# Two-layer graph network in raw Bass: completion wait between the edge-count accumulation and the degree computation, and the phases that follow

A Trainium2 kernel in raw Bass, reviewed for correctness before it was run.

## The reference

~~~python
import numpy as np
import jax
import jax.numpy as jnp
def _softmax(x, axis=-1):
    return jax.nn.softmax(x, axis=axis)
def _gelu(x):
    return jax.nn.gelu(x, approximate=True)
def _silu(x):
    return jax.nn.silu(x)
def _sigmoid(x):
    return jax.nn.sigmoid(x)
def _layernorm(x, axis=-1, eps=1e-05):
    m = jnp.mean(x, axis=axis, keepdims=True)
    v = jnp.var(x, axis=axis, keepdims=True)
    return (x - m) / jnp.sqrt(v + eps)
def _scatter_add(tgt, idx, src, axis=0):
    return tgt.at[idx].add(src)
def _segment_sum(src, seg, n):
    return jax.ops.segment_sum(src, seg, n)
kernel_name = 'mk_gnn_preln_d2_gnn_r8_4fd009'
def setup_inputs(seed: int=0):
    np.random.seed(seed)
    _w = jnp.asarray
    def _rec_inputs():
        import jax
        import jax.numpy as jnp
        _gk = jax.random.key(seed)
        x = -0.0002117 + 1 * jax.random.normal(jax.random.fold_in(_gk, 1), (1250, 512), jnp.float32)
        _s = jax.random.randint(jax.random.fold_in(_gk, 2), (20000,), 0, 1250, jnp.int32)
        _d = jax.random.randint(jax.random.fold_in(_gk, 3), (20000,), 0, 1250, jnp.int32)
        _loop = jnp.arange(1250, dtype=jnp.int32)
        src = jnp.concatenate([_s, _d, _loop])
        dst = jnp.concatenate([_d, _s, _loop])
        _o = jnp.argsort(dst, stable=True)
        src = src[_o]
        dst = dst[_o]
        edge_attr_512 = -8.16379e-05 + 0.999858 * jax.random.normal(jax.random.fold_in(_gk, 12), (41250, 512), jnp.float32)
        return (x, src, dst, edge_attr_512)
    x, src, dst, edge_attr_512 = _rec_inputs()
    def _L0_gnn_setup():
        import jax, jax.numpy as jnp
        import numpy as np
        N_NODES = 6250
        N_EDGES = 50000
        IN_DIM = 512
        OUT_DIM = 512
        key = jax.random.key(seed)
        k1, k2, k3, k4 = jax.random.split(key, 4)
        x = jax.random.normal(k1, (N_NODES, IN_DIM), dtype=jnp.float32)
        edge_index = jax.random.randint(k2, (2, N_EDGES), 0, N_NODES, dtype=jnp.int64)
        W = jax.random.normal(k3, (OUT_DIM, IN_DIM), dtype=jnp.float32) / np.sqrt(IN_DIM)
        b = jax.random.normal(k4, (OUT_DIM,), dtype=jnp.float32) * 0.01
        return {'x': x, 'edge_index': edge_index, 'W': W, 'b': b}
    _L0_gnn_all = _L0_gnn_setup()
    _L0_gnn_in = {k: v for k, v in _L0_gnn_all.items() if k in ('W', 'b')}
    del _L0_gnn_all
    def _L1_gnn_setup():
        import jax, jax.numpy as jnp
        import numpy as np
        N_NODES = 2500
        N_EDGES = 25000
        N_SEG = 16
        EXTENT = 32
        N_PATHS = 64
        OP_SIZE = N_SEG * EXTENT
        key = jax.random.key(seed)
        k1, k2, k3, k4, k5, k6 = jax.random.split(key, 6)
        x_nodes = jax.random.normal(k1, (N_NODES, OP_SIZE), dtype=jnp.float32)
        x_edges = jax.random.normal(k2, (N_EDGES, OP_SIZE), dtype=jnp.float32)
        path_coeffs = jax.random.normal(k3, (N_PATHS,), dtype=jnp.float32)
        src = jax.random.randint(k4, (N_EDGES,), 0, N_NODES, dtype=jnp.int64)
        dst = jax.random.randint(k5, (N_EDGES,), 0, N_NODES, dtype=jnp.int64)
        path_indices = jax.random.randint(k6, (N_PATHS, 3), 0, N_SEG, dtype=jnp.int64)
        return {'x_nodes': x_nodes, 'x_edges': x_edges, 'path_coeffs': path_coeffs, 'src': src, 'dst': dst, 'path_indices': path_indices}
    _L1_gnn_all = _L1_gnn_setup()
    _L1_gnn_in = {k: v for k, v in _L1_gnn_all.items() if k in ('path_coeffs', 'path_indices')}
    del _L1_gnn_all
    return {'x': x, 'src': src, 'dst': dst, 'edge_attr_512': edge_attr_512, 'L0_gnn_W': _L0_gnn_in['W'], 'L0_gnn_b': _L0_gnn_in['b'], 'L1_gnn_path_coeffs': _L1_gnn_in['path_coeffs'], 'L1_gnn_path_indices': _L1_gnn_in['path_indices']}
def reference(x, src, dst, edge_attr_512, L0_gnn_W, L0_gnn_b, L1_gnn_path_coeffs, L1_gnn_path_indices):
    import jax
    import jax.numpy as jnp
    def _L0_gnn_ref(x, edge_index, W, b):
        import jax, jax.numpy as jnp
        import numpy as np
        N_NODES = 6250
        N_EDGES = 50000
        IN_DIM = 512
        OUT_DIM = 512
        n = x.shape[0]
        loops = jnp.arange(n, dtype=edge_index.dtype)
        row = jnp.concatenate([edge_index[0], loops])
        col = jnp.concatenate([edge_index[1], loops])
        deg = jax.ops.segment_sum(jnp.ones(row.shape[0], dtype=x.dtype), row, num_segments=n)
        dis = jax.lax.rsqrt(deg)
        norm = dis[row] * dis[col]
        h = x @ W.T + b
        out = jax.ops.segment_sum(norm[:, None] * h[row], col, num_segments=n)
        return jax.nn.relu(out)
    def _L1_gnn_ref(x_nodes, x_edges, path_coeffs, src, dst, path_indices):
        import jax, jax.numpy as jnp
        import numpy as np
        N_NODES = 2500
        N_EDGES = 25000
        N_SEG = 16
        EXTENT = 32
        N_PATHS = 64
        OP_SIZE = N_SEG * EXTENT
        n_nodes = x_nodes.shape[0]
        x1 = x_nodes[src].reshape(-1, N_SEG, EXTENT)
        x2 = x_edges.reshape(-1, N_SEG, EXTENT)
        i1, i2, i3 = (path_indices[:, 0], path_indices[:, 1], path_indices[:, 2])
        contrib = path_coeffs[None, :, None] * x1[:, i1, :] * x2[:, i2, :]
        edge_out = jnp.zeros((x2.shape[0], N_SEG, EXTENT), x_nodes.dtype).at[:, i3, :].add(contrib)
        out = jnp.zeros((n_nodes, OP_SIZE), x_nodes.dtype).at[dst].add(edge_out.reshape(-1, OP_SIZE))
        return out
    edge_index = jnp.stack([src, dst])
    h = jnp.maximum(_layernorm(x, axis=-1), 0.0)
    x = x + _L0_gnn_ref(h, edge_index, L0_gnn_W, L0_gnn_b)
    h = jnp.maximum(_layernorm(x, axis=-1), 0.0)
    x = x + _L1_gnn_ref(h, edge_attr_512, L1_gnn_path_coeffs, src, dst, L1_gnn_path_indices)
    return x
_drawn_inputs = setup_inputs
def setup_inputs(seed=0):
    import zlib
    import numpy as np
    out = dict(_drawn_inputs(seed))
    spreads = {}
    factors = {'L0_gnn_b': 7.841}
    for name, (base, spread) in spreads.items():
        noise = np.random.default_rng([zlib.crc32(name.encode()), seed]).standard_normal(out[name].shape)
        drawn = base * np.exp(spread * noise) if base else spread * noise
        out[name] = jnp.asarray(drawn.astype(out[name].dtype))
    for name, factor in factors.items():
        out[name] = (out[name] * factor).astype(out[name].dtype)
    return out
~~~

## The kernel before

This version failed with a data race:

~~~text
RaceCondition: Single-core race (core 0)
READ(q_mem) without proper synchronization with prior op WRITE(q_mem) which is DVE instruction #779, but this READ is only synchronized with DVE instructions through #778.
Prior Instruction I-1922 : DVE TensorTensor out=[dt.float32@q_mem_set:R[DVE_tmp_1925][[15360, 128], [1408, 4], [1, 128]]] in=[dt.float32@ps3_set:[[512, 128], [1, 512]], dt.float32@q_mem_set:R[DVE_tmp_1925][[15360, 128], [1408, 4], [1, 128]]] op=AluOpType.add 
Current Instruction I-1947 : DVE TensorReduce wait:S[hw_ready]>=10 out=[dt.float32@x1_mem_set+12492:[[15360, 128], [1, 10]]] in=[dt.float32@q_mem_set:[[15360, 128], [1408, 10], [1, 1408]]] op=AluOpType.add axis=AxisListType.X  update:S[g_ready]++1
~~~

~~~python
import concourse.bass as bass
from concourse import mybir
from contextlib import ExitStack
def gnn_layers_kernel(nc, x, src, dst, edge_attr, W, bias, coeffs, paths, out):
    fp32, bf16, fp16 = mybir.dt.float32, mybir.dt.bfloat16, mybir.dt.float16
    i32, i16, u32 = mybir.dt.int32, mybir.dt.int16, mybir.dt.uint32
    ALU, ACT, AX = mybir.AluOpType, mybir.ActivationFunctionType, mybir.AxisListType
    ds = bass.ds
    P = 128
    N, D = x.shape
    E = edge_attr.shape[0]
    NP = coeffs.shape[0]
    U = 32
    EPS = 1e-5
    C = -(-N // P)
    LAST = N - (C - 1) * P
    K = D // P
    T = 15
    TI = 2 * T
    ITEMS = -(-E // (P * TI))
    FULL = E // (P * T)
    TAIL = (E - FULL * P * T) // T
    assert FULL == 2 * ITEMS - 1 and FULL * P * T + TAIL * T == E
    COLS = ITEMS * TI
    WINDOWS = N // P + 2
    G = 4
    PG = NP // G
    TURN = 2 * G
    RING = 6
    CW = C * P
    AW = CW + P
    NOWHERE = 8192
    BANK = 512
    src_full = src[0:FULL * P * T].rearrange("(b p t) -> p b t", p=P, t=T)
    dst_full = dst[0:FULL * P * T].rearrange("(b p t) -> p b t", p=P, t=T)
    src_tail = src[FULL * P * T:E].rearrange("(p t) -> p t", t=T)
    dst_tail = dst[FULL * P * T:E].rearrange("(p t) -> p t", t=T)
    edge_full = edge_attr[0:FULL * P * T, :].rearrange("(b p t) d -> p b (t d)", p=P, t=T)
    edge_tail = edge_attr[FULL * P * T:E, :].rearrange("(p t) d -> p (t d)", t=T)
    h2_dram = nc.dram_tensor("h2_rows", (N, D), fp32).ap()
    ctx = ExitStack()
    with ctx:
        def sb(name, shape, dt):
            return ctx.enter_context(nc.sbuf_tensor(name, shape, dt))
        def sem(name):
            return ctx.enter_context(nc.semaphore(name))
        x1_mem = sb("x1_mem", [P, 2 * T * D], fp32)
        x2_mem = sb("x2_mem", [P, 2 * T * D], fp32)
        q_mem = sb("q_mem", [P, 2 * T * PG * U], fp32)
        hot_mem = sb("hot_mem", [P, 2 * T * P], fp32)
        x1 = [x1_mem[:, j * T * D:(j + 1) * T * D].rearrange("p (t d) -> p t d", d=D) for j in range(2)]
        x2 = [x2_mem[:, j * T * D:(j + 1) * T * D].rearrange("p (t d) -> p t d", d=D) for j in range(2)]
        q = [q_mem[:, s * T * PG * U:(s + 1) * T * PG * U].rearrange("p (t n u) -> p t n u", n=PG, u=U)
             for s in range(2)]
        hot = [hot_mem[:, j * T * P:(j + 1) * T * P].rearrange("p (t n) -> p t n", n=P) for j in range(2)]
        class Carve:
            def __init__(self, mem):
                self.mem, self.at = mem, 0
            def take(self, words):
                self.at += words
                return self.mem[:, self.at - words:self.at]
        in_x2, in_x1, in_q, in_hot = Carve(x2_mem), Carve(x1_mem), Carve(q_mem), Carve(hot_mem)
        h1T = in_x2.take(K * CW).rearrange("p (k n) -> p k n", k=K)
        w_rows = in_x2.take(K * D).rearrange("p (k n) -> p k n", k=K)
        wT = in_x2.take(K * D).rearrange("p (k n) -> p k n", k=K)
        h1 = in_x2.take(2 * D).rearrange("p (s n) -> p s n", s=2)
        src_hot = in_x2.take(RING * CW // 2).bitcast(bf16).rearrange("p (r n) -> p r n", r=RING)
        dst_hot = in_x2.take(RING * P // 2).bitcast(bf16).rearrange("p (r n) -> p r n", r=RING)
        iota_h = in_x2.take(CW // 2).bitcast(fp16)
        ident = in_x2.take(P)
        hw = in_x1.take(C * D).rearrange("p (c n) -> p c n", c=C)
        xs = in_x1.take(C * D).rearrange("p (c n) -> p c n", c=C)
        counts = in_x1.take(CW)
        src_f = in_x1.take(COLS)
        rel0 = in_x1.take(TI)
        bias_b = in_x1.take(D)
        stats = in_x1.take(C * 6).rearrange("p (c n) -> p c n", c=C)
        mv = in_x1.take(C * 2).rearrange("p (c n) -> p c n", c=C)
        rstd = in_x1.take(C)
        shift = in_x1.take(C)
        deg = in_x1.take(C)
        dis = in_x1.take(C)
        dst_i = in_x1.take(COLS).bitcast(i32)
        span = in_x1.take(2 * ITEMS)
        span_all = in_x1.take(2 * ITEMS)
        tmp_c = in_x1.take(COLS)
        countsT = in_q.take(C * AW).rearrange("p (c n) -> p c n", c=C)
        iota_i = hot_mem[:, 0:CW].bitcast(i32)
        y = in_hot.take(2 * D).rearrange("p (s n) -> p s n", s=2)
        h2 = in_hot.take(2 * D).rearrange("p (s n) -> p s n", s=2)
        stats2 = in_hot.take(6)
        mv2 = in_hot.take(2)
        rs2 = in_hot.take(2 * 2).rearrange("p (s n) -> p s n", s=2)
        dst_f = sb("dst_f", [P, COLS], fp32)
        src_i = sb("src_i", [P, COLS], i32)
        src_now = sb("src_now", [P, 2, T], i32)
        iota_f = sb("iota_f", [P, P], fp32)
        base_f = sb("base_f", [P, ITEMS], fp32)
        bases = sb("bases", [P, ITEMS, WINDOWS], fp32)
        meta = sb("meta", [P, 2 * ITEMS], i32)
        coef = sb("coef", [P, NP], fp32)
        path_i = sb("path_i", [1, NP * 3], i32)
        i12 = sb("i12", [1, NP, 2], i16)
        i3 = sb("i3", [1, NP], i16)
        rel1 = sb("rel1", [P, 2, T], fp32)
        S = sb("S", [P, 2, PG * U], fp32)
        acc = sb("acc", [P, D], fp32)
        ps = [ctx.enter_context(nc.psum_tensor(f"ps{i}", [P, BANK], fp32)) for i in range(8)]
        x_in, idx_in, w_in, small_in = sem("x_in"), sem("idx_in"), sem("w_in"), sem("small_in")
        pads_set, iota_done, ident_done = sem("pads_set"), sem("iota_done"), sem("ident_done")
        consts_ready, zeros_set, countsT_init = sem("consts_ready"), sem("zeros_set"), sem("countsT_init")
        span_ready, span_reduced, meta_ready = sem("span_ready"), sem("span_reduced"), sem("meta_ready")
        v_chain, a_chain, g_chain = sem("v_chain"), sem("a_chain"), sem("g_chain")
        var_ready, root_ready = sem("var_ready"), sem("root_ready")
        norm_ready, h1_ready, h1_transposed = sem("norm_ready"), sem("h1_ready"), sem("h1_transposed")
        h1T_ready, w_transposed, wT_ready = sem("h1T_ready"), sem("w_transposed"), sem("wT_ready")
        hw_summed, hw_ready = sem("hw_summed"), sem("hw_ready")
        hots_ready, hots_used = sem("hots_ready"), sem("hots_used")
        counts_saved = sem("counts_saved")
        counts_transposed, counts_added = sem("counts_transposed"), sem("counts_added")
        g_ready, agg_summed, y_ready = sem("g_ready"), sem("agg_summed"), sem("y_ready")
        xs_ready, h2_ready = sem("xs_ready"), sem("h2_ready")
        h2_stored, xs_stored, pad_stored = sem("h2_stored"), sem("xs_stored"), sem("pad_stored")
        x1_in = [sem(f"x1_in{j}") for j in range(2)]
        x2_in = [sem(f"x2_in{j}") for j in range(2)]
        multiplied, summed = sem("multiplied"), sem("summed")
        hot_ready, saved, s_free = sem("hot_ready"), sem("saved"), sem("s_free")
        idx_copied, out_added = sem("idx_copied"), sem("out_added")
        pool_steps = sem("pool_steps")
        def group(turn, s):
            return turn * TURN + TURN + s + 1
        def group_before(turn, s):
            return turn * TURN + s + 1
        def turns(eng, first, body):
            with eng.Fori(0, ITEMS) as item:
                one_item(eng, item, first, body)
        def one_item(eng, item, count, body):
            base = eng.value_load(meta[0:1, ds(item, 1)], min_val=0, max_val=N - 1)
            far = eng.value_load(meta[0:1, ds(item + ITEMS, 1)], min_val=0, max_val=N - 1)
            with eng.Fori(0, (far >> 7) + 1) as window:
                turn = eng.snap(count, min_val=0, max_val=ITEMS * WINDOWS - 1)
                body(item, window, turn, base)
                eng.reg_add(count, count, 1)
        def counter(eng, name):
            r = eng.alloc_register(name)
            eng.reg_mov(r, 0)
            return r
        block = ctx.enter_context(nc.Block())
        @block.sync
        def _(sp):
            sp.wait_ge(pads_set, 3)
            sp.dma_start(xs[:, 0:C - 1, :], x[0:(C - 1) * P, :].rearrange("(c p) d -> p c d", p=P)).then_inc(x_in, 16)
            sp.dma_start(xs[0:LAST, C - 1, :], x[(C - 1) * P:N, :]).then_inc(x_in, 16)
            sp.dma_start(w_rows, W.rearrange("(k p) d -> p k d", p=P)).then_inc(w_in, 16)
            sp.dma_start(bias_b, bias.rearrange("(a n) -> a n", a=1).broadcast_to([P, D])).then_inc(small_in, 16)
            sp.dma_start(coef[:, :], coeffs.rearrange("(a n) -> a n", a=1).broadcast_to([P, NP])).then_inc(small_in, 16)
            sp.dma_start(path_i[:, :], paths.rearrange("(a n) c -> a (n c)", a=1)).then_inc(small_in, 16)
            sp.wait_ge(meta_ready, 1)
            turn_count = counter(sp, "sp_turn")
            def load(j, turn, tail, b):
                sp.wait_ge(multiplied, group_before(turn, j * G + G - 1))
                if tail:
                    sp.dma_start(x2_mem[0:TAIL, j * T * D:(j + 1) * T * D], edge_tail).then_inc(x2_in[j], 16)
                else:
                    sp.dma_start(x2_mem[:, j * T * D:(j + 1) * T * D], edge_full[:, ds(b, 1), :].rearrange("p b n -> p (b n)")).then_inc(x2_in[j], 16)
            def body(item, window, turn, base):
                for j in range(2):
                    load(j, turn, False, item * 2 + j)
            def body_last(item, window, turn, base):
                load(0, turn, False, item * 2)
                load(1, turn, True, None)
            sp.wait_ge(g_ready, 1)
            with sp.Fori(0, ITEMS - 1) as item:
                one_item(sp, item, turn_count, body)
            one_item(sp, ITEMS - 1, turn_count, body_last)
        @block.gpsimd
        def _(pool):
            nc.gpsimd.memset(xs[96:P, C - 1, :], 0.0).then_inc(pads_set, 1)
            pool.wait_ge(pads_set, 1)
            nc.gpsimd.memset(dst_i, NOWHERE).then_inc(pads_set, 1)
            nc.gpsimd.memset(src_i[:, :], 0).then_inc(pads_set, 1)
            nc.gpsimd.iota(iota_i, pattern=[[1, CW]], base=0, channel_multiplier=0).then_inc(iota_done, 1)
            nc.gpsimd.memset(ident, 0.0).then_inc(g_chain, 1)
            pool.wait_ge(g_chain, 1)
            nc.gpsimd.affine_select(out=ident, in_=ident, compare_op=ALU.not_equal, fill=1.0, base=0,
                                    pattern=[[-1, P]], channel_multiplier=1).then_inc(ident_done, 1)
            nc.gpsimd.memset(acc[:, :], 0.0).then_inc(zeros_set, 1)
            nc.gpsimd.memset(counts, 0.0).then_inc(zeros_set, 1)
            pool.wait_ge(span_ready, 1)
            nc.gpsimd.partition_all_reduce(span_all, span, P, bass.bass_isa.ReduceOp.max).then_inc(span_reduced, 1)
            nc.gpsimd.memset(countsT, 0.0).then_inc(g_chain, 1)
            pool.wait_ge(g_chain, 2)
            pool.wait_ge(ident_done, 1)
            for c in range(C):
                nc.gpsimd.tensor_copy(countsT[:, c, c * P:(c + 1) * P], ident).then_inc(countsT_init, 1)
            pool.wait_ge(zeros_set, 1)
            pool.dma_start(out[N:N + P, :], acc[:, :]).then_inc(pad_stored, 16)
            pool.wait_ge(meta_ready, 1)
            pool.wait_ge(h2_stored, 16 * C)
            pool.wait_ge(xs_stored, 16 * C)
            pool.wait_ge(pad_stored, 16)
            pool.sem_inc(s_free, 2)
            turn_count = counter(pool, "pool_turn")
            row_reg = counter(pool, "pool_row")
            i3_regs = [pool.alloc_register(f"i3_{n}") for n in range(PG)]
            def mix(turn):
                pool.wait_ge(out_added, turn * 16)
                pool.sem_inc(pool_steps, 1)
                nc.gpsimd.memset(acc[:, :], 0.0).then_inc(g_chain, 1)
                for g in range(G):
                    pool.load(i3_regs, i3[0:1, g * PG:(g + 1) * PG])
                    pool.wait_ge(saved, turn * G + g + 1)
                    for n in range(PG):
                        to = pool.snap(i3_regs[n], min_val=0, max_val=D - U)
                        last = nc.gpsimd.tensor_tensor(acc[:, ds(to, U)], acc[:, ds(to, U)],
                                                       S[:, g % 2, n * U:(n + 1) * U], ALU.add)
                    last.then_inc(s_free, 1)
                pool.wait_ge(s_free, turn * G + G + 2)
                row = pool.snap(row_reg, min_val=0, max_val=N - 1)
                pool.dma_start(out[ds(row, P), :], acc[:, :], accum_op=ALU.add).then_inc(out_added, 16)
            def body(item, window, turn, base):
                for j in range(2):
                    pool.wait_ge(multiplied, group_before(turn, j * G + G - 1))
                    nc.gpsimd.tensor_copy(src_now[:, j, :], src_i[:, ds((item * 2 + j) * T, T)]).then_inc(idx_copied, 1)
                    pool.wait_ge(idx_copied, turn * 2 + j + 1)
                    pool.sem_inc(pool_steps, 1)
                    for t in range(T):
                        pool.indirect_dma_start(x1[j][:, t, :], None, h2_dram[:, :],
                                                bass.IndirectOffsetOnAxis(ap=src_now[:, j, t:t + 1].bitcast(u32), axis=0)
                                                ).then_inc(x1_in[j], 16)
                mix(turn)
                pool.reg_mov(row_reg, base + window * P)
            turns(pool, turn_count, body)
            mix(pool.snap(turn_count, min_val=1, max_val=ITEMS * WINDOWS))
            pool.wait_ge(out_added, pool.snap(turn_count, min_val=1, max_val=ITEMS * WINDOWS) * 16 + 16)
        @block.vector
        def _(dve):
            chain = [0]
            def link(ins):
                chain[0] += 1
                ins.then_inc(v_chain, 1)
                dve.wait_ge(v_chain, chain[0])
            dve.wait_ge(iota_done, 1)
            nc.vector.tensor_copy(iota_h, iota_i).then_inc(consts_ready, 1)
            nc.vector.tensor_copy(iota_f[:, :], iota_i[:, 0:P]).then_inc(consts_ready, 1)
            dve.wait_ge(idx_in, 64)
            nc.vector.tensor_copy(src_f, src_i[:, :])
            link(nc.vector.tensor_copy(dst_f[:, :], dst_i))
            link(nc.vector.tensor_scalar(tmp_c, dst_f[:, :], -1.0, None, ALU.mult))
            nc.vector.tensor_reduce(span[:, 0:ITEMS], tmp_c.rearrange("p (i t) -> p i t", t=TI), AX.X, ALU.max)
            link(nc.vector.tensor_scalar(dst_i.bitcast(fp32), dst_f[:, :], float(NOWHERE), None, ALU.is_lt))
            link(nc.vector.tensor_tensor(tmp_c, dst_i.bitcast(fp32), dst_f[:, :], ALU.mult))
            nc.vector.tensor_reduce(span[:, ITEMS:2 * ITEMS], tmp_c.rearrange("p (i t) -> p i t", t=TI), AX.X,
                                    ALU.max).then_inc(span_ready, 1)
            dve.wait_ge(span_reduced, 1)
            link(nc.vector.tensor_scalar(base_f[:, :], span_all[:, 0:ITEMS], -1.0, None, ALU.mult))
            for k in range(WINDOWS):
                nc.vector.tensor_scalar(bases[:, :, k], base_f[:, :], float(k * P), None, ALU.add)
            link(nc.vector.tensor_tensor(tmp_c[:, 0:ITEMS], span_all[:, ITEMS:2 * ITEMS], base_f[:, :], ALU.subtract))
            link(nc.vector.tensor_copy(meta[:, 0:ITEMS], base_f[:, :]))
            nc.vector.tensor_copy(meta[:, ITEMS:2 * ITEMS], tmp_c[:, 0:ITEMS]).then_inc(meta_ready, 1)
            dve.wait_ge(x_in, 32)
            for c in range(C):
                last = nc.vector.bn_stats(stats[:, c, :], xs[:, c, :])
            link(last)
            for c in range(C):
                last = nc.vector.bn_aggr(mv[:, c, :], stats[:, c, :])
            link(last)
            nc.vector.tensor_scalar(rstd, mv[:, :, 1], EPS, None, ALU.add).then_inc(var_ready, 1)
            dve.wait_ge(root_ready, 1)
            link(nc.vector.reciprocal(rstd, rstd))
            link(nc.vector.tensor_tensor(shift, mv[:, :, 0], rstd, ALU.mult))
            nc.vector.tensor_scalar(shift, shift, -1.0, None, ALU.mult).then_inc(norm_ready, 1)
            dve.wait_ge(small_in, 48)
            pv = path_i[:, :].rearrange("a (n c) -> a n c", c=3)
            nc.vector.tensor_scalar(i12[:, :, :], pv[:, :, 0:2], U, None, ALU.mult)
            link(nc.vector.tensor_scalar(i3[:, :], pv[:, :, 2], U, None, ALU.mult))
            for k in range(K):
                dve.wait_ge(w_transposed, k + 1)
                nc.vector.tensor_copy(wT[:, k, :], ps[2 + k % 2][:, :]).then_inc(wT_ready, 1)
            for c in range(C + 1):
                if c < C:
                    dve.wait_ge(h1_transposed, c + 1)
                    nc.vector.tensor_copy(h1T[:, :, c * P:(c + 1) * P],
                                          ps[c % 2][:, :].rearrange("p (k n) -> p k n", k=K)).then_inc(h1T_ready, 1)
                if c:
                    dve.wait_ge(hw_summed, c)
                    nc.vector.tensor_tensor(hw[:, c - 1, :], ps[4 + (c - 1) % 2][:, :], bias_b, ALU.add).then_inc(hw_ready, 1)
            dve.wait_ge(consts_ready, 2)
            dve.wait_ge(countsT_init, C)
            turn_count = counter(dve, "dve_turn0")
            row_reg = counter(dve, "dve_row")
            chained = chain[0]
            def add_counts(turn):
                dve.wait_ge(counts_transposed, turn + 1)
                row = dve.snap(row_reg, min_val=0, max_val=N - 1)
                for b in range(3):
                    n = min(4, C - 4 * b)
                    to = countsT[:, 4 * b:4 * b + n, ds(row, P)]
                    last = nc.vector.tensor_tensor(to, ps[3 + b][:, 0:n * P].rearrange("p (c n) -> p c n", n=P), to, ALU.add)
                last.then_inc(counts_added, 1)
            def count_body(item, window, turn, base):
                dve.wait_ge(hots_ready, turn * TI)
                nc.vector.tensor_scalar(rel0, dst_f[:, ds(item * TI, TI)],
                                        bases[:, ds(item, 1), ds(window, 1)].rearrange("p a b -> p (a b)"),
                                        None, ALU.subtract).then_inc(v_chain, 1)
                dve.wait_ge(v_chain, turn + (chained + 1))
                for t in range(TI):
                    dve.wait_ge(hots_used, turn * TI + (t + 1))
                    nc.vector.tensor_scalar(dst_hot[:, t % RING, :], iota_h[:, 0:P], rel0[:, t:t + 1], None, ALU.is_equal)
                    nc.vector.tensor_scalar(src_hot[:, t % RING, :], iota_h, src_f[:, ds(item * TI + t, 1)], None,
                                            ALU.is_equal).then_inc(hots_ready, 1)
                    if t == RING:
                        add_counts(turn)
                dve.reg_mov(row_reg, base + window * P)
            turns(dve, turn_count, count_body)
            add_counts(dve.snap(turn_count, min_val=1, max_val=ITEMS * WINDOWS))
            dve.wait_ge(counts_added, dve.snap(turn_count, min_val=1, max_val=ITEMS * WINDOWS) + 1)
            dve.wait_ge(hw_ready, C)
            nc.vector.tensor_reduce(deg, countsT, AX.X, ALU.add).then_inc(g_ready, 1)
            dve.wait_ge(g_ready, 1)
            nc.vector.tensor_scalar(dis, deg, 1.0, None, ALU.mult).then_inc(var_ready, 1)
            dve.wait_ge(root_ready, 2)
            nc.vector.reciprocal(dis, dis).then_inc(g_ready, 1)
            dve.wait_ge(g_ready, 2)
            for c in range(C):
                nc.vector.tensor_scalar(hw[:, c, :], hw[:, c, :], dis[:, c:c + 1], None, ALU.mult).then_inc(g_ready, 1)
            for c in range(C):
                dve.wait_ge(y_ready, c + 1)
                nc.vector.tensor_tensor(xs[:, c, :], xs[:, c, :], y[:, c % 2, :], ALU.add).then_inc(xs_ready, 1)
                dve.wait_ge(xs_ready, 5 * c + 1)
                nc.vector.bn_stats(stats2, xs[:, c, :]).then_inc(xs_ready, 1)
                dve.wait_ge(xs_ready, 5 * c + 2)
                nc.vector.bn_aggr(mv2, stats2).then_inc(xs_ready, 1)
                dve.wait_ge(xs_ready, 5 * c + 3)
                if c >= 2:
                    dve.wait_ge(h2_ready, c - 1)
                nc.vector.tensor_scalar(rs2[:, c % 2, 0:1], mv2[:, 1:2], EPS, None, ALU.add).then_inc(var_ready, 1)
                dve.wait_ge(root_ready, c + 3)
                nc.vector.reciprocal(rs2[:, c % 2, 0:1], rs2[:, c % 2, 0:1]).then_inc(xs_ready, 1)
                dve.wait_ge(xs_ready, 5 * c + 4)
                nc.vector.tensor_scalar(rs2[:, c % 2, 1:2], mv2[:, 0:1], rs2[:, c % 2, 0:1], -1.0, ALU.mult,
                                        ALU.mult).then_inc(xs_ready, 1)
            dve.sem_inc(multiplied, TURN)
            turn_count = counter(dve, "dve_turn1")
            regs = [dve.alloc_register(f"i12_{n}") for n in range(PG)]
            def product_body(item, window, turn, base):
                for j in range(2):
                    for g in range(G):
                        s = j * G + g
                        for half in range(2):
                            p0 = g * PG + half * (PG // 2)
                            dve.load(regs, i12[0:1, p0:p0 + PG // 2, :].rearrange("a n c -> a (n c)"))
                            if g == 0 and half == 0:
                                dve.wait_ge(x1_in[j], turn * (16 * T) + 16 * T)
                                dve.wait_ge(x2_in[j], turn * 16 + 16)
                            if half == 0:
                                dve.wait_ge(summed, group(turn, s - 2))
                            for n in range(PG // 2):
                                a = dve.snap(regs[2 * n], min_val=0, max_val=D - U)
                                b = dve.snap(regs[2 * n + 1], min_val=0, max_val=D - U)
                                last = nc.vector.scalar_tensor_tensor(
                                    out=q[s % 2][:, :, half * (PG // 2) + n, :], in0=x1[j][:, :, ds(a, U)],
                                    scalar=coef[:, p0 + n:p0 + n + 1], in1=x2[j][:, :, ds(b, U)],
                                    op0=ALU.mult, op1=ALU.mult)
                        last.then_inc(multiplied, 1)
            turns(dve, turn_count, product_body)
        @block.scalar
        def _(act):
            act.wait_ge(pads_set, 3)
            act.dma_start(src_i[:, 0:FULL * T].rearrange("p (b t) -> p b t", t=T), src_full).then_inc(idx_in, 16)
            act.dma_start(dst_i[:, 0:FULL * T].rearrange("p (b t) -> p b t", t=T), dst_full).then_inc(idx_in, 16)
            act.dma_start(src_i[0:TAIL, FULL * T:COLS], src_tail).then_inc(idx_in, 16)
            act.dma_start(dst_i[0:TAIL, FULL * T:COLS], dst_tail).then_inc(idx_in, 16)
            act.wait_ge(x_in, 32)
            act.wait_ge(var_ready, 1)
            nc.scalar.activation(rstd, rstd, ACT.Sqrt).then_inc(root_ready, 1)
            act.wait_ge(norm_ready, 1)
            for c in range(C):
                if c >= 2:
                    act.wait_ge(h1_transposed, c - 1)
                nc.scalar.activation(h1[:, c % 2, :], xs[:, c, :], ACT.Relu, bias=shift[:, c:c + 1],
                                     scale=rstd[:, c:c + 1]).then_inc(h1_ready, 1)
            act.wait_ge(meta_ready, 1)
            act.wait_ge(zeros_set, 2)
            turn_count = counter(act, "act_turn0")
            def save_body(item, window, turn, base):
                act.wait_ge(counts_transposed, turn + 1)
                act.wait_ge(hots_used, turn * TI + (RING + TI))
                for b in range(3):
                    n = min(BANK, N - BANK * b)
                    nc.scalar.activation(counts[:, BANK * b:BANK * b + n], ps[b][:, 0:n], ACT.Copy).then_inc(counts_saved, 1)
            turns(act, turn_count, save_body)
            act.wait_ge(var_ready, 2)
            nc.scalar.activation(dis, dis, ACT.Sqrt).then_inc(root_ready, 1)
            act.wait_ge(g_ready, 2 + C)
            for c in range(C):
                rows = P if c < C - 1 else LAST
                act.wait_ge(agg_summed, c + 1)
                nc.scalar.activation(y[:, c % 2, :], ps[6 + c % 2][:, :], ACT.Relu, scale=dis[:, c:c + 1]).then_inc(y_ready, 1)
                act.wait_ge(var_ready, c + 3)
                nc.scalar.activation(rs2[:, c % 2, 0:1], rs2[:, c % 2, 0:1], ACT.Sqrt).then_inc(root_ready, 1)
                act.wait_ge(xs_ready, 5 * c + 5)
                if c >= 2:
                    act.wait_ge(h2_stored, 16 * (c - 1))
                nc.scalar.activation(h2[:, c % 2, :], xs[:, c, :], ACT.Relu, bias=rs2[:, c % 2, 1:2],
                                     scale=rs2[:, c % 2, 0:1]).then_inc(h2_ready, 1)
                act.dma_start(out[c * P:c * P + rows, :], xs[0:rows, c, :]).then_inc(xs_stored, 16)
                act.wait_ge(h2_ready, c + 1)
                act.dma_start(h2_dram[c * P:c * P + rows, :], h2[0:rows, c % 2, :]).then_inc(h2_stored, 16)
            act.wait_ge(h2_stored, 16 * C)
            turn_count = counter(act, "act_turn1")
            def one_hots(j, item, window, turn):
                act.wait_ge(summed, group_before(turn, j * G + G - 1))
                nc.scalar.activation(rel1[:, j, :], dst_f[:, ds((item * 2 + j) * T, T)], ACT.Identity, scale=-1.0,
                                     bias=bases[:, ds(item, 1), ds(window, 1)].rearrange("p a b -> p (a b)")).then_inc(a_chain, 1)
                act.wait_ge(a_chain, turn * 4 + 2 * j + 1)
                for t in range(T):
                    last = nc.scalar.activation(hot[j][:, t, :], iota_f[:, :], ACT.Abs, bias=rel1[:, j, t:t + 1])
                last.then_inc(a_chain, 1)
                act.wait_ge(a_chain, turn * 4 + 2 * j + 2)
                nc.scalar.activation(hot[j], hot[j], ACT.Relu, scale=-1.0, bias=1.0).then_inc(hot_ready, 1)
            def save(turn):
                for g in range(G):
                    act.wait_ge(summed, group_before(turn, G + g))
                    act.wait_ge(s_free, turn * G + g + 1)
                    nc.scalar.activation(S[:, g % 2, :], ps[g][:, :], ACT.Copy).then_inc(saved, 1)
            def act_body(item, window, turn, base):
                one_hots(0, item, window, turn)
                save(turn)
                one_hots(1, item, window, turn)
            turns(act, turn_count, act_body)
            save(act.snap(turn_count, min_val=1, max_val=ITEMS * WINDOWS))
        @block.tensor
        def _(pe):
            pe.wait_ge(ident_done, 1)
            pe.wait_ge(w_in, 16)
            for k in range(K):
                if k >= 2:
                    pe.wait_ge(wT_ready, k - 1)
                for o in range(K):
                    last = nc.tensor.transpose(ps[2 + k % 2][:, o * P:(o + 1) * P], w_rows[:, o, k * P:(k + 1) * P], ident)
                last.then_inc(w_transposed, 1)
            pe.wait_ge(wT_ready, K)
            for c in range(C + 1):
                if c < C:
                    pe.wait_ge(h1_ready, c + 1)
                    if c >= 2:
                        pe.wait_ge(h1T_ready, c - 1)
                    for k in range(K):
                        last = nc.tensor.transpose(ps[c % 2][:, k * P:(k + 1) * P], h1[:, c % 2, k * P:(k + 1) * P], ident)
                    last.then_inc(h1_transposed, 1)
                if c:
                    e = c - 1
                    pe.wait_ge(h1T_ready, c)
                    if e >= 2:
                        pe.wait_ge(hw_ready, e - 1)
                    for k in range(K):
                        last = nc.tensor.matmul(ps[4 + e % 2][:, :], h1T[:, k, e * P:(e + 1) * P], wT[:, k, :],
                                                start=(k == 0), stop=(k == K - 1))
                    last.then_inc(hw_summed, 1)
            pe.wait_ge(meta_ready, 1)
            pe.wait_ge(hw_ready, C)
            pe.wait_ge(zeros_set, 2)
            pe.sem_inc(hots_used, RING)
            pe.sem_inc(counts_added, 1)
            turn_count = counter(pe, "pe_turn0")
            def transpose_counts(turn):
                pe.wait_ge(counts_added, turn + 1)
                for c in range(C):
                    last = nc.tensor.transpose(ps[3 + c // 4][:, (c % 4) * P:(c % 4 + 1) * P],
                                               counts[:, c * P:(c + 1) * P], ident)
                last.then_inc(counts_transposed, 1)
            def count_body(item, window, turn, base):
                pe.wait_ge(counts_saved, turn * 3)
                for t in range(TI):
                    pe.wait_ge(hots_ready, turn * TI + (t + 1))
                    for b in range(3):
                        n = min(BANK, N - BANK * b)
                        last = nc.tensor.matmul(ps[b][:, 0:n], dst_hot[:, t % RING, :],
                                                src_hot[:, t % RING, BANK * b:BANK * b + n],
                                                start=(t == 0), stop=(t == TI - 1))
                    last.then_inc(hots_used, 1)
                    if t == RING - 1:
                        transpose_counts(turn)
            turns(pe, turn_count, count_body)
            pe.wait_ge(counts_saved, pe.snap(turn_count, min_val=1, max_val=ITEMS * WINDOWS) * 3)
            transpose_counts(pe.snap(turn_count, min_val=1, max_val=ITEMS * WINDOWS))
            pe.wait_ge(g_ready, 2 + C)
            for c in range(C):
                if c >= 2:
                    pe.wait_ge(y_ready, c - 1)
                for m in range(C):
                    last = nc.tensor.matmul(ps[6 + c % 2][:, :], countsT[:, m, c * P:(c + 1) * P], hw[:, m, :],
                                            start=(m == 0), stop=(m == C - 1))
                last.then_inc(agg_summed, 1)
            turn_count = counter(pe, "pe_turn1")
            pe.wait_ge(zeros_set, 1)
            for g in range(G):
                last = nc.tensor.matmul(ps[g][:, :], acc[:, 0:P], acc[:, :], start=True, stop=True)
            last.then_inc(summed, TURN)
            def sum_body(item, window, turn, base):
                for j in range(2):
                    pe.wait_ge(hot_ready, turn * 2 + j + 1)
                    for g in range(G):
                        s = j * G + g
                        pe.wait_ge(multiplied, group(turn, s))
                        if j == 0:
                            pe.wait_ge(saved, turn * G + g + 1)
                        for t in range(T):
                            last = nc.tensor.matmul(ps[g][:, :], hot[j][:, t, :],
                                                    q[s % 2][:, t, :, :].rearrange("p n u -> p (n u)"),
                                                    start=(j == 0 and t == 0), stop=(j == 1 and t == T - 1))
                        last.then_inc(summed, 1)
            turns(pe, turn_count, sum_body)
_INS = ["x", "src", "dst", "edge_attr_512", "L0_gnn_W", "L0_gnn_b", "L1_gnn_path_coeffs", "L1_gnn_path_indices"]
def kernel(**inputs):
    import numpy as _np
    import concourse.bacc as _bacc
    from concourse import mybir as _mybir
    from concourse.bass_utils import run_bass_kernel_spmd as _run
    nc = _bacc.Bacc("TRN2", target_bir_lowering=False, num_devices=1)
    arrays, args = {}, []
    for name in _INS:
        a = _np.ascontiguousarray(inputs[name])
        arrays[f"in_{name}"] = a
        args.append(nc.dram_tensor(f"in_{name}", a.shape, _mybir.dt.from_np(a.dtype), kind="ExternalInput").ap())
    n, d = arrays["in_x"].shape
    args.append(nc.dram_tensor("out_0", (n + 128, d), _mybir.dt.float32, kind="ExternalOutput").ap())
    gnn_layers_kernel(nc, *args)
    r = _run(nc, [arrays], core_ids=[0])
    return r.results[0]["out_0"][:n]
~~~

## The change

The kernel builds a dense edge-count matrix on TensorE, uses it as the normalised adjacency of the first layer, then runs a gather, multiply and one-hot-sum pipeline for the second layer. VectorE adds each transposed count block into `countsT` and must see all of them before it reduces rows into degrees. The change raises the `counts_added` threshold so that the reduction starts only after the last block, added behind the loop, has completed.

~~~diff
--- before.py
+++ after.py
@@ -314,9 +314,9 @@
                         add_counts(turn)
                 dve.reg_mov(row_reg, base + window * P)
             turns(dve, turn_count, count_body)
             add_counts(dve.snap(turn_count, min_val=1, max_val=ITEMS * WINDOWS))
-            dve.wait_ge(counts_added, dve.snap(turn_count, min_val=1, max_val=ITEMS * WINDOWS) + 1)
+            dve.wait_ge(counts_added, dve.snap(turn_count, min_val=1, max_val=ITEMS * WINDOWS) + 2)
             dve.wait_ge(hw_ready, C)
             nc.vector.tensor_reduce(deg, countsT, AX.X, ALU.add).then_inc(g_ready, 1)
             dve.wait_ge(g_ready, 1)
             nc.vector.tensor_scalar(dis, deg, 1.0, None, ALU.mult).then_inc(var_ready, 1)
~~~

## The check

The check is the build for the chip, then a run in the instruction-level simulator with its race detector on. The run must end, and the outputs must be finite and agree with the reference within bounds. The ways it can end:

A. it passes
B. a data race: two accesses to the same memory (SBUF, PSUM or DRAM) that nothing orders, a PSUM bank conflict among them
C. a semaphore race: a wait that different increments can meet, or an increment or clear that is not ordered with a wait and can change what the wait sees
D. deadlock or hang: instructions wait on each other for ever, whether the build finds the cycle, the simulator stops, or the run times out
E. NaN or inf turns up in an output or on the way
F. wrong values: finite, but they differ from the reference by more than the check allows
G. a read of memory that was never written or still holds another tile's data, or an access out of bounds
H. the build refuses the kernel: no space, an operand or instruction that the hardware rules do not allow, or a check of the builder such as low-precision accumulation
I. the chip stops the program with an error

## The review, before the run

**The changed wait.** `pe.sem_inc(counts_added, 1)` gives 1. `add_counts` runs once per turn and once after the loop, so for R turns the total is R + 2. The old threshold R + 1 was already met before the last add, which matches the report (#779 is the first of its three adds). R + 2 covers all three, is reachable, and needs every increment, so it is not ambiguous. TensorE's last `transpose_counts` needs R + 1, so there is no cycle.

**Degree and aggregation.**
- `g_ready` reaches 1, 2, then 2 + C; TensorE and ScalarE wait for 2 + C before using `countsT`, `hw` and the finished `dis`, and ScalarE's earlier Sqrt of `dis` waits for `var_ready` ≥ 2. Safe.
- `ps[6 + c % 2]` is first used here and reuse waits on `y_ready`. Safe.
- `xs_ready` rises 5 per chunk and the waits 5c+1 to 5c+5 match. `rs2`, `mv2`, `stats2` and `y` are each reused behind a wait. Safe.
- Pad rows: `xs` pads are zero and the self-loop identity keeps `deg` at least 1, so no inf.

**Doubtful: `h2_stored`.** `act.wait_ge(h2_stored, 16 * (c - 1))` at c = 2 waits for 16 while stores 0 and 1 may both be in flight on one semaphore. The Trainium skill's DMA page warns that partial completions of two transfers can meet such a count. Both come from the ACT queue, so a checker that treats that queue as ordered accepts it.

**Overlays entering layer two.**
- Gathers into `x1` wait for `xs_stored` and `h2_stored` at 16·C. Safe.
- Loads into `x2` wait for `g_ready` and `multiplied`. Safe.
- Products into `q` over `countsT` wait for `summed` ≥ 7, which the priming matmul's `then_inc(summed, TURN)` supplies. Safe.
- `hot` over `y`/`h2` waits for all of `h2_stored`. Safe.

**Least trusted: `acc` at the start of layer two.** TensorE primes the banks with `nc.tensor.matmul(ps[g][:, :], acc[:, 0:P], acc[:, :], ...)`, a read of `acc` issued after the aggregation matmuls. GpSimd rewrites `acc` in `mix(0)` with `nc.gpsimd.memset(acc[:, :], 0.0).then_inc(g_chain, 1)`.

GpSimd's waits before that memset include:
- `h2_stored`, `xs_stored`: these lead back through ScalarE to `agg_summed`, the matmul before the priming ones.
- `multiplied` ≥ 4 and ≥ 8: met by `dve.sem_inc(multiplied, TURN)`, issued before VectorE waits on `summed`.
- `out_added` ≥ 0: empty.
- `idx_copied`: GpSimd's own.

The first wait that carries the priming matmul to GpSimd is `pool.wait_ge(saved, turn * G + g + 1)`, which comes after the memset. The write therefore has no ordering with TensorE's read. Both sides hold zeros, so values survive, but a detector that counts synchronised instructions per engine should report it.

**Second `acc` suspicion.** No wait on `g_chain` follows that memset, and the `tensor_tensor(acc, acc, S)` adds follow one another with no wait, although destinations can repeat. Each Q7 core handles the same partitions in order, so the chip should be right. The detector did flag the same-engine pair on VectorE, and the setup code waits in similar Pool pairs such as `ident`.

**Steady state.** `s_free` starts at 2 and gains 4 per turn; saves need turn·4+g+1. `summed` and `multiplied` both start at 8, consistent with `group` and `group_before`. `out_added` has one DMA in flight. The last `save` and `mix` flush the final window. No deadlock found.

**Bounds and values.** E = 41250 gives ITEMS = 11, FULL = 21, TAIL = 62. Rows reach 1249 + 128 = 1377, under AW = 1408 and N + P = 1378. Tail slots have `dst` 8192 and get zero one-hots; stale tail edge data is finite. The arithmetic matches the reference.

Chances: A 12%, B 67%, C 11%, D 3%, E 1%, F 3%, G 1%, H 1%, I 1%.

Forecast: B

## The result

The version failed with a semaphore race.

~~~text
SemaphoreRace: Activation (I-4235) waits for semaphore $136 h2_stored >= 16, which can be met by Activation (I-4219) (incremented it to 16) and also by Activation (I-4228) (incremented it to 32): on hardware the wait may pass after either.
~~~

## The repair

A later version passed the same check. Against the failing version:

~~~diff
--- before.py
+++ after.py
@@ -13,6 +13,7 @@
     U = 32
     EPS = 1e-5
     C = -(-N // P)
+    assert C % 2 == 0
     LAST = N - (C - 1) * P
     K = D // P
     T = 15
@@ -120,12 +121,14 @@
         counts_transposed, counts_added = sem("counts_transposed"), sem("counts_added")
         g_ready, agg_summed, y_ready = sem("g_ready"), sem("agg_summed"), sem("y_ready")
         xs_ready, h2_ready = sem("xs_ready"), sem("h2_ready")
-        h2_stored, xs_stored, pad_stored = sem("h2_stored"), sem("xs_stored"), sem("pad_stored")
+        h2_stored = [sem(f"h2_stored{i}") for i in range(2)]
+        xs_stored, pad_stored = sem("xs_stored"), sem("pad_stored")
         x1_in = [sem(f"x1_in{j}") for j in range(2)]
         x2_in = [sem(f"x2_in{j}") for j in range(2)]
         multiplied, summed = sem("multiplied"), sem("summed")
         hot_ready, saved, s_free = sem("hot_ready"), sem("saved"), sem("s_free")
         idx_copied, out_added = sem("idx_copied"), sem("out_added")
+        mixed = sem("mixed")
         pool_steps = sem("pool_steps")
         def group(turn, s):
             return turn * TURN + TURN + s + 1
@@ -196,9 +199,11 @@
             pool.wait_ge(zeros_set, 1)
             pool.dma_start(out[N:N + P, :], acc[:, :]).then_inc(pad_stored, 16)
             pool.wait_ge(meta_ready, 1)
-            pool.wait_ge(h2_stored, 16 * C)
+            for i in range(2):
+                pool.wait_ge(h2_stored[i], 16 * (C // 2))
             pool.wait_ge(xs_stored, 16 * C)
             pool.wait_ge(pad_stored, 16)
+            pool.wait_ge(summed, TURN)
             pool.sem_inc(s_free, 2)
             turn_count = counter(pool, "pool_turn")
             row_reg = counter(pool, "pool_row")
@@ -206,16 +211,19 @@
             def mix(turn):
                 pool.wait_ge(out_added, turn * 16)
                 pool.sem_inc(pool_steps, 1)
-                nc.gpsimd.memset(acc[:, :], 0.0).then_inc(g_chain, 1)
+                pool.sem_clear(mixed)
+                nc.gpsimd.memset(acc[:, :], 0.0).then_inc(mixed, 1)
                 for g in range(G):
                     pool.load(i3_regs, i3[0:1, g * PG:(g + 1) * PG])
                     pool.wait_ge(saved, turn * G + g + 1)
+                    pool.sem_inc(pool_steps, 1)
                     for n in range(PG):
                         to = pool.snap(i3_regs[n], min_val=0, max_val=D - U)
-                        last = nc.gpsimd.tensor_tensor(acc[:, ds(to, U)], acc[:, ds(to, U)],
-                                                       S[:, g % 2, n * U:(n + 1) * U], ALU.add)
-                    last.then_inc(s_free, 1)
-                pool.wait_ge(s_free, turn * G + G + 2)
+                        pool.wait_ge(mixed, g * PG + n + 1)
+                        nc.gpsimd.tensor_tensor(acc[:, ds(to, U)], acc[:, ds(to, U)],
+                                                S[:, g % 2, n * U:(n + 1) * U], ALU.add).then_inc(mixed, 1)
+                    pool.wait_ge(mixed, g * PG + PG + 1)
+                    pool.sem_inc(s_free, 1)
                 row = pool.snap(row_reg, min_val=0, max_val=N - 1)
                 pool.dma_start(out[ds(row, P), :], acc[:, :], accum_op=ALU.add).then_inc(out_added, 16)
             def body(item, window, turn, base):
@@ -402,13 +410,14 @@
                 nc.scalar.activation(rs2[:, c % 2, 0:1], rs2[:, c % 2, 0:1], ACT.Sqrt).then_inc(root_ready, 1)
                 act.wait_ge(xs_ready, 5 * c + 5)
                 if c >= 2:
-                    act.wait_ge(h2_stored, 16 * (c - 1))
+                    act.wait_ge(h2_stored[c % 2], 16 * (c // 2))
                 nc.scalar.activation(h2[:, c % 2, :], xs[:, c, :], ACT.Relu, bias=rs2[:, c % 2, 1:2],
                                      scale=rs2[:, c % 2, 0:1]).then_inc(h2_ready, 1)
                 act.dma_start(out[c * P:c * P + rows, :], xs[0:rows, c, :]).then_inc(xs_stored, 16)
                 act.wait_ge(h2_ready, c + 1)
-                act.dma_start(h2_dram[c * P:c * P + rows, :], h2[0:rows, c % 2, :]).then_inc(h2_stored, 16)
-            act.wait_ge(h2_stored, 16 * C)
+                act.dma_start(h2_dram[c * P:c * P + rows, :], h2[0:rows, c % 2, :]).then_inc(h2_stored[c % 2], 16)
+            for i in range(2):
+                act.wait_ge(h2_stored[i], 16 * (C // 2))
             turn_count = counter(act, "act_turn1")
             def one_hots(j, item, window, turn):
                 act.wait_ge(summed, group_before(turn, j * G + G - 1))
~~~

## Which parts matter

Each of these was run through the same check:

- only the part of the repair at lines 16 to 16 (from `LAST = N - (C - 1) * P`) of the failing version: failed with a semaphore race, as before
- the repair without its part at lines 16 to 16 (from `LAST = N - (C - 1) * P`) of the failing version: passed the check
- the repair without its part at lines 209 to 209 (from `nc.gpsimd.memset(acc[:, :], 0.0).then_inc(g_chain, 1)`) of the failing version: deadlocked ("DeadlockException: Deadlock detected! / simulate(): machine quiescent with 41 timeline(s) still parked — deadlock: /   core 0 I-4562: parked on SemWait { wait: SyncWait { sync_type: semaphore, id: 148, ant_name: Some("s_free"), wait_mode: sem_ge_reg, wait_value: None, wait_reg: Some("Activation_tmp_4559") }, receive_overhead_ns: 8 }")
- the repair without its part at lines 213 to 218 (from `for n in range(PG):`) of the failing version: failed with a data race ("RaceCondition: Single-core race (core 0) / READ(acc) without proper synchronization with prior op WRITE(acc) which is Pool instruction #60, but this READ is only synchronized with Pool instructions through #44. / Prior Instruction I-386 :  PL Memset out=[dt.float32@acc_set:[[512, 128], [1, 512]]] mode=Const constant=0  update:S[mixed]++1")

## Why

**The fault.** Layer one stores each chunk of `h2` from the Activation queue, and every store raises the same semaphore:

`act.dma_start(h2_dram[c * P:c * P + rows, :], h2[0:rows, c % 2, :]).then_inc(h2_stored, 16)`

Before chunk c overwrites its half of `h2`, Activation waits with `act.wait_ge(h2_stored, 16 * (c - 1))`. This wait is meant to say that store c − 2 has finished.

**The arithmetic.** The wait is guarded by `if c >= 2`, so chunks 0 and 1 issue their stores with no wait on `h2_stored` between them. At c = 2 the threshold is 16 · 1 = 16. The total still to come from stores 0 and 1 is 32, so 16 is half of it. The message says the same: a wait for 16, one DMA that brings the count to 16 and another that brings it to 32, so "on hardware the wait may pass after either". The pattern goes on for every later chunk: at c = 3 the threshold is 32 while three stores (48) have been issued.

The waits for 16 · C on `h2_stored` are not at fault. With N = 1250, C is 10, and 160 needs every store.

**What removes it.** The repair makes `h2_stored` a list of two. Store c raises `h2_stored[c % 2]`, and the wait becomes `act.wait_ge(h2_stored[c % 2], 16 * (c // 2))`. At c = 2, semaphore 0 has had only store 0 issued on it, and the threshold is 16. At c = 4 it has stores 0 and 2, and the threshold is 32. At c = 9, semaphore 1 has stores 1, 3, 5 and 7, and the threshold is 64. Each wait now needs every increment issued so far on its semaphore, so nothing else can meet it. The final waits become 16 · 5 on each. This cures the ambiguity rather than hiding it.

No run applies or omits the split alone. The runs that keep it report no semaphore race, and the one run without it repeats the original failure.

**What has nothing to do with it.** The line `assert C % 2 == 0` changes nothing here: alone it fails as before, and the rest passes without it. It only guards `C // 2`.

The `mixed` chain cures a different fault that lies later. With the waits before the adds left out, the checker reports that a read of `acc` is not ordered behind the memset. By reading, the failing version has the same gap, but it stopped earlier.

The deadlock run is an artefact of a half-applied chain. The memset no longer raises `mixed`, so GpSimd's first `pool.wait_ge(mixed, g * PG + n + 1)`, a wait for 1, never passes. The later `pool.sem_inc(s_free, 1)` is never reached and `s_free` stays at 2. In the first turn Activation's `save` passes its waits for 1 and 2 and would park at the third, a wait for 3.

**The change under review.** The new threshold on `counts_added` seems right. The change does not touch the `h2_stored` lines, which stood the same in the version before. Activation's wait at c = 2 stands behind `act.wait_ge(g_ready, 2 + C)`, which needs the degree reduction first, and the earlier `q_mem` race is not reported. The passing version keeps that threshold.

**Not settled.** No run isolates `pool.wait_ge(summed, TURN)`, which orders the `acc` memset behind the priming matmuls. Whether the checker would report that pair without it is not run.

## On a chip

It could do harm on a chip: the Trainium skill's page "DMA: Bandwidth & Descriptors" says that a count shared by two DMAs in flight can be filled by the later one's early engine completions, with stale data observed on trn2. Here eight engines done with both stores would give 16 while the other eight still read `h2[:, 0, :]`, so chunk 2's Relu could overwrite rows of chunk 0 before they reach `h2_dram`. This rests on that page and the code; no chip run is shown.

## The review in hindsight

The review found the right line, `act.wait_ge(h2_stored, 16 * (c - 1))`, with the right trip and threshold, but forecast B. The step that went wrong is: "Both come from the ACT queue, so a checker that treats that queue as ordered accepts it." That the checker does so was assumed. The DMA page it had just cited says that completion is not FIFO per issuing engine, because one DMA spreads over up to 16 engines that finish independently.

The order of the code would also have ranked the suspects. GpSimd reaches `mix(0)` and its `acc` memset only behind `pool.wait_ge(h2_stored, 16 * C)`, which needs all ten stores. Activation meets the ambiguous wait at c = 2, before it issues the third. So the semaphore race comes first in execution even if every `acc` suspicion is true.

Of those, the second, the adds after the memset with no wait, was borne out: the repair without the waits in that loop fails with a data race on `acc`. The one given the least trust, the priming matmul against the memset, was not isolated by any run.

## What to carry to other kernels

For each wait on a DMA semaphore, add up every increment that may have been issued on it, from any engine, by the time the wait passes. If the threshold is less than that sum, several DMAs may be able to meet it, and sharing one issuing queue does not make it safe. For a double buffer, give each slot its own semaphore, and check that each wait needs all that has been issued on it. When several suspicions stand, place them in execution order, since each failing run shown here reports one fault and an earlier one can hide a later one.
